# A change to a kernel

A Trainium2 kernel in raw Bass. Each change is traced through the code before it is run; then its result is given, and at the end why.

## The inputs

From the reference program:

~~~python
kernel_name = 'mk_gnn_preln_d4_gnn_r64_570b59'
~~~

The reference program's inputs, by name, type and shape:

~~~text
x: float32 [100000, 64]
src: int32 [25000]
dst: int32 [25000]
edge_attr_32: float32 [25000, 32]
L0_gnn_W_msg_w: float32 [64, 160]
L0_gnn_W_msg_b: float32 [64]
L0_gnn_W_w: float32 [128, 160]
L0_gnn_W_b: float32 [128]
L0_gnn_a: float32 [128, 1]
L1_gnn_fc_w: float32 [64, 64]
L1_gnn_fc_b: float32 [64]
L2_gnn_W1: float32 [64, 64]
L2_gnn_b1: float32 [64]
L2_gnn_W2: float32 [64, 64]
L2_gnn_b2: float32 [64]
L3_gnn_W1: float32 [64, 64]
L3_gnn_b1: float32 [64]
L3_gnn_W2: float32 [64, 64]
L3_gnn_b2: float32 [64]
~~~

## The kernel

This version passes the check below. Parts that the changes do not touch are left out, as marked.

~~~python
from contextlib import ExitStack
import concourse.bass as bass
from concourse import mybir
from concourse.alu_op_type import AluOpType as ALU
F32 = mybir.dt.float32
F16 = mybir.dt.float16
I32 = mybir.dt.int32
U8 = mybir.dt.uint8
ACT = mybir.ActivationFunctionType
AX = mybir.AxisListType
P = 128
N = 100000
E = 25000
F = 64
EF = 32
HQ = 98
TILES = 2 * HQ
HE = HQ * P
EPAD = TILES * P
COLS = TILES * F
ROWS = HE // 256
KP = 64 + ROWS
GP = 4
GROUPS = -(-HQ // GP)
W = GP * P
GT = 4
UR = 1024
NODE_UNITS = -(-N // UR)
HI = 128
LO = 784
HALF = LO // 2
EPS = 1e-5
FAR = 1e30
NOWHERE = float(1 << 20)
BEYOND = 32768.0
LEAD = 12
# ... lines 37 to 45 stand in the diff
    if isinstance(value, int):
        if value <= 0:
            return
# ... lines 49 to 51 left out
def sems(nc, ctx, prefix, names):
# ... lines 53 to 55 left out
    for name, _, ring in (n.partition(":") for n in names.split()):
        if ring == "n":
            out[name] = made(name, (1, 2, 3))
        elif ring:
# ... lines 60 to 63 left out
def one(name, ctx, nc):
    sem = nc.alloc_semaphore(name)
    ctx.phase_sems.append(sem)
# ... lines 67 to 79 left out
def build(nc, A, out):
    with ExitStack() as top:
        def sb(name, shape, dt=F32, ctx=top):
            return ctx.enter_context(nc.sbuf_tensor(name, shape, dt))
        def dram(name, shape, dt=F32):
            return nc.dram_tensor(name, shape, dt).ap()
        bank = [top.enter_context(nc.psum_tensor(f"bank{i}", [P, 512], F32)) for i in range(8)]
        C = dict(
            ident=sb("ident", [P, P]), center=sb("center", [P, P]), mean=sb("mean", [P, P]),
# ... lines 89 to 93 left out
            crossf=sb("crossf", [P, 1]), k_same=sb("k_same", [P, 256]), k_prod=sb("k_prod", [P, 256]),
            r_open=sb("r_open", [1, KP]), r_nopen=sb("r_nopen", [1, KP]),
            same=sb("same", [P, HE], U8), keep=sb("keep", [P, COLS]))
# ... lines 97 to 103 stand in the diff
        K = dict(nc=nc, A=A, out=out, bank=bank, C=C, D=D, sb=sb)
        with ExitStack() as early:
            C.update(
# ... lines 107 to 121 left out
def index_phase(K, outer):
    nc, A, C, D, bank = K["nc"], K["A"], K["C"], K["D"], K["bank"]
    H = dict(
# ... lines 125 to 128 left out
        xin=K["sb"]("xin", [P, XRING, 2 * W], F32, outer))
# ... lines 130 to 132 left out
    with Phase(nc) as ctx:
        def sb(name, shape, dt=F32):
            return ctx.enter_context(nc.sbuf_tensor(name, shape, dt))
# ... lines 136 to 162 left out
        with nc.Block() as block:
# ... lines 164 to 166 left out
            def _(v):
# ... lines 168 to 277 left out
                for o, at, rows_ in ((C["v_s"], 256, F), (C["v_d"], 257, F), (C["v_e"], 258, EF)):
                    for i in range(2):
                        part = slice(i * rows_, i * rows_ + rows_)
# ... lines 281 to 361 left out
            def _(pe):
# ... lines 363 to 399 left out
                pe.matmul(bank[7][0:2, 260:260 + P], half[:, :], C["mean"][:, :], start=True, stop=True) \
# ... lines 401 to 412 left out
def gather_tile(eng, dest, table, bound, index):
    return eng.indirect_dma_start(out=dest, out_offset=None, in_=table,
                                  in_offset=bass.IndirectOffsetOnAxis(ap=index, axis=0),
                                  bounds_check=bound, oob_is_err=False)
def fetch_node_rows(eng, A, C, H, bound, i):
# ... lines 418 to 420 left out
    t = 2 * GP * g + j
    index, sem = (C["dst"], H["landed"]["xd_in"][k]) if target else (C["src"], H["landed"]["xs_in"][k])
    gather_tile(eng, H["xin"][:, k, target * w + j * F:target * w + j * F + F], A["x"], bound, index[:, t:t + 1]) \
# ... lines 424 to 430 stand in the diff
        def sb(name, shape, dt=F32):
            return ctx.enter_context(nc.sbuf_tensor(f"fr_{name}", shape, dt))
        s_hi, s_lo = sb("s_hi", [P, R, HI], F16), sb("s_lo", [P, R, LO], F16)
# ... lines 434 to 437 left out
        xin = H["xin"]
        cent, square, hh = sb("cent", [P, 2 * W]), sb("square", [P, 2 * W]), sb("hh", [P, 2, 2 * W])
        mean, var, lnv, rstd = (sb(a, [P, 16]) for a in ("mean", "var", "lnv", "rstd"))
        h1T, hdT, eT = sb("h1T", [P, W]), sb("hdT", [P, W]), sb("eT", [F, W])
        x2 = sb("x2", [P, 2, W])
        xu, ucent, usq = sb("xu", [P, 3, 2 * W]), sb("ucent", [P, 2 * W]), sb("usq", [P, 2 * W])
        umean, uvar, ulnv, urstd = (sb(a, [P, 16]) for a in ("umean", "uvar", "ulnv", "urstd"))
        edge, logit = sb("edge", [P, 2, W // 2]), sb("logit", [2, 2, W])
        s = sems(nc, ctx, "fr", "zeroed hot far hot_d counted tabled logged rooted stored looked kx2:2 kxd:4 kh:2 x2 edges:2 "
                 "mean cent squared var lnv rstd hh h1_t hd_t e_t h1T hdT e0T e1T msg logits msg_out logit_out klog:2 "
                 "u_in:3 u_kept:3 umean ucent usq uvar ulnv urstd uh u_x2")
        s.update(H["landed"])
        def w_of(g):
            return pairs_of(g) * P
        def tiles(g):
            return 2 * pairs_of(g)
        def rows3(a, g):
            return a[:, 0:2 * w_of(g)].rearrange("p (t f) -> p t f", f=F)
        def of_group(a, g):
            return a[:, g * W:g * W + w_of(g)]
        def wide(col, g):
            t = 2 * tiles(g)
            return col[:, 0:t].rearrange("p (t o) -> p t o", o=1).broadcast_to([P, t, F])
        def landed(g):
            return 16 * sum(tiles(j) for j in range(g + 1) if j % XR == g % XR)
# ... lines 463 to 466 left out
        def counts(g):
            first = LEAD + g * SHARED
            return range(first, min(first + SHARED // 2, TILES)), range(first + SHARED // 2, min(first + SHARED, TILES))
        last_count = -(-(TILES - LEAD) // SHARED) - 1
        with nc.Block() as block:
            @block.sync
            def _(sp):
                def load_edges(g):
# ... lines 475 to 479 left out
                    at = EPAD - g * W - m * P
                    sp.dma_start(e[:, 0:m, 0, :], A["edge_attr_32"][g * W:g * W + m * P, :]
                                 .rearrange("(q p) f -> p q f", p=P)).then_inc(s["edges"][k], 16)
                    if g > 0:
                        sp.dma_start(e[:, 0:m, 1, :], A["edge_attr_32"][at:at + m * P, :]
                                     .rearrange("(q p) f -> p q f", p=P)).then_inc(s["edges"][k], 16)
                    else:
                        whole = (E - at) // P
                        sp.dma_start(e[:, 0:whole, 1, :], A["edge_attr_32"][at:at + whole * P, :]
                                     .rearrange("(q p) f -> p q f", p=P)).then_inc(s["edges"][k], 16)
                        sp.dma_start(e[0:E - at - whole * P, whole, 1, :], A["edge_attr_32"][at + whole * P:E, :]) \
                            .then_inc(s["edges"][k], 16)
                def load_units(g):
# ... lines 493 to 499 stand in the diff
                def keep_units(g):
                    sp.wait_ge(s["u_x2"], g + 1)
                    sp.dma_start(D["nx"][:, 2 * g * W:2 * g * W + 2 * W], xu[:, g % 3, :]).then_inc(s["u_kept"][g % 3], 16)
                def keep_rows(g):
                    k, w = g % XR, w_of(g)
                    sp.wait_ge(s["xd_in"][k], landed(g))
                    sp.dma_start(of_group(D["res"][0], g), xin[:, k, w:2 * w]).then_inc(s["kxd"][k], 16)
                def keep_h(g):
                    sp.wait_ge(s["hh"], g + 1)
                    sp.dma_start(of_group(D["local"][0], g), hh[:, g % 2, 0:w_of(g)]).then_inc(s["kh"][g % 2], 16)
                    sp.wait_ge(s["x2"], g + 1)
                    sp.dma_start(of_group(D["lx"], g), x2[:, g % 2, 0:w_of(g)]).then_inc(s["kx2"][g % 2], 16)
                def keep_logits(g):
                    sp.wait_ge(s["logit_out"], g + 1)
                    m = w_of(g) // 256
                    for h in range(2):
                        sp.dma_start(C["k_logit"][64 * h + 2 * g:64 * h + 2 * g + m, :],
                                     logit[h:h + 1, g % 2, 0:w_of(g)].rearrange("o (c k) -> o c k", k=256)) \
# ... lines 518 to 522 left out
                for t in range(n + 2):
# ... lines 524 to 529 left out
                    if 0 <= t - 1 < un:
                        keep_units(t - 1)
                    if t + 2 < un:
                        load_units(t + 2)
                    if t == last_count + 2:
                        sp.wait_ge(s["tabled"], 4)
                        sp.wait_ge(s["rooted"], 2)
                        sp.dma_start(D["table"].rearrange("(p m l) c -> p m l c", m=2, p=HI), tab[:, :, :, :]) \
# ... lines 538 to 543 left out
                for k in range(3):
                    sp.wait_ge(s["u_kept"][k], (un - k + 2) // 3 * 16)
# ... lines 546 to 550 left out
            def _(gp):
                bound, bound_t = limit(gp, "x_limit", N), limit(gp, "table_limit", HI * LO)
# ... lines 553 to 559 left out
                for t in range(LOOK_FRONT):
                    gather_tile(gp, C["found"][:, t, :], D["table"], bound_t, C["look"][:, t:t + 1]) \
# ... lines 562 to 564 left out
            def _(pe):
                def count(t):
# ... lines 567 to 569 left out
                    for m in range(2):
                        part = slice(m * HALF, m * HALF + HALF)
# ... lines 572 to 626 left out
            def _(act):
# ... lines 628 to 650 left out
                def deviations(g):
                    t, w = 2 * tiles(g), 2 * w_of(g)
                    act.wait_ge(s["cent"], g + 1)
                    act.activation(square[:, 0:w], cent[:, 0:w], ACT.Square).then_inc(s["squared"], 1)
                    if g < un:
                        unit_squares(g)
                    act.wait_ge(s["var"], g + 1)
                    act.activation(lnv[:, 0:t], var[:, 0:t], ACT.Ln, bias=C["eps"][:, 0:1], scale=1.0 / F) \
                        .then_inc(s["lnv"], 1)
                    act.wait_ge(s["lnv"], g + 1)
                    act.activation(rstd[:, 0:t], lnv[:, 0:t], ACT.Exp, scale=-0.5).then_inc(s["rstd"], 1)
                def unit_squares(g):
                    act.wait_ge(s["ucent"], g + 1)
                    act.activation(usq[:, :], ucent[:, :], ACT.Square).then_inc(s["usq"], 1)
                def unit_deviations(g):
# ... lines 666 to 669 left out
                    act.activation(urstd[:, :], ulnv[:, :], ACT.Exp, scale=-0.5).then_inc(s["urstd"], 1)
# ... lines 671 to 682 left out
                for t in range(n + 1):
# ... lines 684 to 695 left out
                    if t == last_count + 1:
# ... lines 697 to 699 left out
                        act.activation(tab[:, :, :, 1], deg[:, :, :], ACT.Exp, scale=-0.5).then_inc(s["rooted"], 1)
            @block.vector
            def _(v):
# ... lines 703 to 711 left out
                def center(g):
# ... lines 713 to 715 left out
                    v.tensor_reduce(mean[:, 0:2 * tiles(g)], rows3(x, g), AX.X, ALU.add).then_inc(s["mean"], 1)
                    v.wait_ge(s["mean"], g + 1)
                    v.scalar_tensor_tensor(rows3(cent, g), wide(mean, g), -1.0 / F, rows3(x, g), ALU.mult, ALU.add) \
                        .then_inc(s["cent"], 1)
# ... lines 720 to 725 left out
                def variance(g):
                    v.wait_ge(s["squared"], g + 1)
                    v.tensor_reduce(var[:, 0:2 * tiles(g)], rows3(square, g), AX.X, ALU.add).then_inc(s["var"], 1)
                def normalise(g):
                    k = g % 2
                    v.wait_ge(s["rstd"], g + 1)
                    if g >= 2:
                        v.wait_ge(s["h1_t"], g - 1)
                        v.wait_ge(s["hd_t"], g - 1)
                        v.wait_ge(s["kh"][k], g // 2 * 16)
                    v.scalar_tensor_tensor(rows3(hh[:, k, :], g), rows3(cent, g), 0.0, wide(rstd, g), ALU.max, ALU.mult) \
                        .then_inc(s["hh"], 1)
                    v.wait_ge(s["hh"], g + 1)
                    if g >= 2:
                        v.wait_ge(s["kx2"][k], g // 2 * 16)
                    v.tensor_tensor(x2[:, k, 0:w_of(g)], xin[:, g % XR, 0:w_of(g)], hh[:, k, 0:w_of(g)], ALU.add) \
                        .then_inc(s["x2"], 1)
# ... lines 743 to 786 left out
def softmax_phase(K):
    nc, C, D, bank = K["nc"], K["C"], K["D"], K["bank"]
    with Phase(nc) as ctx:
        def sb(name, shape, dt=F32):
            return ctx.enter_context(nc.sbuf_tensor(f"sm_{name}", shape, dt))
# ... lines 792 to 801 left out
        with nc.Block() as block:
            @block.vector
            def _(v):
# ... lines 805 to 859 left out
                forward("sum", total, C["k_same"], weight, C["r_open"], C["k_prod"], (ALU.mult, ALU.add))
# ... lines 861 to 863 left out
                mark["att"] = n[0]
            @block.tensor
            def _(pe):
                eye, one_ = C["ident"][0:KP, 0:KP], unit[0:1, 0:1]
                def row(name, a, at):
                    pe.wait_ge(s["v"], mark[name])
                    pe.matmul(bank[0][0:1, 0:KP], a[0:KP, at:at + 1], eye, start=True, stop=True).then_inc(s["pe"], 1)
                def column(name, a, at, to):
                    pe.wait_ge(s["v"], mark[name])
                    pe.matmul(bank[to][0:KP, 0:1], a[0:1, at:at + KP], one_, start=True, stop=True) \
                        .then_inc(s["pe"], 1)
                for up, down, a, b in (("peak", "top", peak, top), ("sum", "share", total, share)):
# ... lines 876 to 881 left out
            def _(act):
                act.wait_ge(s["v"], mark["shifted"])
                act.activation(weight[0:KP, :], weight[0:KP, :], ACT.Exp).then_inc(s["act"], 1)
            @block.gpsimd
            def _(gp):
                bound_t = limit(gp, "table_limit_s", HI * LO)
                for t in range(LOOK_FRONT, LOOK_FRONT + LOOK_SOFT):
                    gather_tile(gp, C["found"][:, t, :], D["table"], bound_t, C["look"][:, t:t + 1]) \
# ... lines 890 to 892 left out
            def _(sp):
                for h in range(2):
                    sp.dma_start(C["same"][F * h:F * h + F, :], D["same"][h:h + 1, :].broadcast_to([F, HE])) \
                        .then_inc(s["stored"], 16)
                sp.wait_ge(s["v"], mark["att"])
                for h in range(2):
# ... lines 899 to 907 stand in the diff
        def sb(name, r, shape=W):
            return ctx.enter_context(K["nc"].sbuf_tensor(f"node_{name}", [P, r, shape], F32))
        self.x_in, self.x2, self.res, self.x3 = sb("x_in", 3), sb("x2", 2), sb("res", 2), sb("x3", 3)
        self.h1, self.cent = sb("h1", 1), sb("cent", 1)
# ... lines 912 to 914 left out
        self.square, self.std = sb("square", 3), sb("std", 2)
        self.mean, self.var, self.lnv, self.rstd = (sb(a, 1, 8) for a in ("mean", "var", "lnv", "rstd"))
        self.s = sems(K["nc"], ctx, "node", "loaded:3 turned x2 res x3 y x4 outT out_rows stored:4 centered:n "
                      "squared:n var:n std:n rstd:n h:n conv1:n act:n conv2:n local_t:4 local_rows:4 mean1 cent1 x2_rows")
    def rows_of(self, a, u):
        first = min((u - LOCALS) * UR, N - UR)
        return a[first:first + UR, :].rearrange("(p r) f -> p r f", r=UR // P)
    def loads(self, u):
        return 16 * (u // 3 + 1)
def node_sync(K, nd, sp):
    s, n, D = nd.s, UNITS, K["D"]
    def load(u):
        need(sp, s["turned"], u - 2)
# ... lines 928 to 935 stand in the diff
                .then_inc(s["loaded"][u % 3], 16)
    def keep_local(kind, u):
        w = pairs_of(u) * P
        sp.wait_ge(s["local_rows"][kind], u + 1)
        sp.dma_start(D["local"][LOCAL_ROWS[kind]][:, u * W:u * W + w], nd.rows[:, kind, 0:w]) \
            .then_inc(s["stored"][kind], 16)
    def write(u):
        i = u - LOCALS
        sp.wait_ge(s["out_rows"], i + 1)
        if u == n - 1:
            sp.wait_ge(s["stored"][(i - 1) % 4], 16 * (LOCALS + (i - 1) // 4 + 1))
        sp.dma_start(nd.rows_of(K["out"], u), nd.rows[:, i % 4, :].rearrange("p (r f) -> p r f", f=F)) \
            .then_inc(s["stored"][i % 4], 16)
    def keep(t):
        if 0 <= t - 4 < LOCALS:
            keep_local(0, t - 4)
            keep_local(2, t - 4)
        if 0 <= t - 6 < LOCALS:
            keep_local(1, t - 6)
            keep_local(3, t - 6)
    def tick(t):
        if t + 2 < n:
            load(t + 2)
        if LOCALS <= t - 7 < n:
            write(t - 7)
    return load, keep, tick
def node_tensor(K, nd, pe):
    s, n, C, bank = nd.s, UNITS, K["C"], K["bank"]
    def local(u):
        return 0 <= u < LOCALS
    def node(u):
        return LOCALS <= u < n
# ... lines 968 to 975 left out
    def variance(i, u):
        pe.wait_ge(s["squared"][i], u + 1)
        pe.matmul(bank[4][:, :], C["mean"][:, :], nd.square[:, i - 1, :], start=True, stop=True) \
            .then_inc(s["var"][i], 1)
# ... lines 980 to 987 left out
    def first(t):
# ... lines 989 to 995 left out
        if local(t - 3):
            if local(t - 6):
                pe.wait_ge(s["local_rows"][3], t - 5)
            elif local(t - 4):
# ... lines 1000 to 1003 left out
    def second(t):
        if node(t - 6):
            if t - 2 < n:
                pe.wait_ge(s["x2"], t - 1)
            else:
                pe.wait_ge(s["out_rows"], t - 6 - LOCALS)
            pe.wait_ge(s["x4"], t - 5 - LOCALS)
            turn(nd.x4[:, (t - 6) % 2, :], s["outT"])
        if 0 <= t - 5 < n:
            if node(t - 6):
                pe.wait_ge(s["y"], t - 5 - LOCALS)
# ... lines 1015 to 1028 left out
        if 0 <= t - 1 < n:
            u = t - 1
            if node(t - 6):
                pe.wait_ge(s["out_rows"], t - 5 - LOCALS)
            elif local(t - 5):
                pe.wait_ge(s["local_rows"][1], t - 4)
            elif local(t - 3):
                pe.wait_ge(s["local_rows"][0], t - 2)
            elif local(t - 6):
# ... lines 1038 to 1047 stand in the diff
    def third(t):
        if 0 <= t - 3 < n:
            center(3, nd.x3[:, (t - 3) % 3, :], s["x3"], t - 3)
# ... lines 1051 to 1062 left out
    return first, second, third
def node_scalar(K, nd, act):
    s, n, C, bank = nd.s, UNITS, K["C"], K["bank"]
    def local(u):
        return 0 <= u < LOCALS
    def log_var(i, u):
        act.wait_ge(s["var"][i], u + 1)
# ... lines 1070 to 1072 left out
    def deviation(i, u):
        act.wait_ge(s["std"][i], u + 1)
        act.activation(nd.std[:, i - 2, :], nd.std[:, i - 2, :], ACT.Exp, scale=-0.5).then_inc(s["rstd"][i], 1)
    def relu(i, u):
# ... lines 1077 to 1081 left out
        elif u > LOCALS:
            act.wait_ge(s["conv2"][3], u - LOCALS)
        act.activation(nd.act[i][:, 0, :], bank[5 if i == 2 else 1][:, :], ACT.Relu, bias=C["bias"][:, 2 * i - 4:2 * i - 3]) \
            .then_inc(s["act"][i], 1)
    def squares(i, u):
        act.wait_ge(s["centered"][i], u + 1)
# ... lines 1088 to 1097 stand in the diff
        act.wait_ge(s["std"][1], i + 1)
        act.activation(nd.rstd[:, 0, :], nd.lnv[:, 0, :], ACT.Exp, scale=-0.5).then_inc(s["rstd"][1], 1)
    def local_copy(kind, u):
# ... lines 1101 to 1108 left out
    def rest(t):
# ... lines 1110 to 1113 left out
        if LOCALS <= t - 6 < n:
            i = t - 6 - LOCALS
            act.wait_ge(s["outT"], i + 1)
            act.wait_ge(s["stored"][i % 4], 16 * (LOCALS + i // 4))
# ... lines 1118 to 1120 left out
        if 0 <= t - 4 < n:
            log_var(3, t - 4)
        if local(t - 5):
# ... lines 1124 to 1130 stand in the diff
            act.wait_ge(s["turned"], u + 1)
            need(act, s["centered"][2], u - 1)
            need(act, s["res"], u - 1)
# ... lines 1134 to 1140 stand in the diff
        if 0 <= t - 1 < n:
            squares(2, t - 1)
        if local(t - 5):
            local_copy(3, t - 5)
    return begin, rest
def node_vector(K, nd, v):
    s, n, C, bank = nd.s, UNITS, K["C"], K["bank"]
    def rows3(a):
        return a.rearrange("p (t f) -> p t f", f=F)
    def wide(col):
        return col[:, 0, :].rearrange("p (t o) -> p t o", o=1).broadcast_to([P, 8, F])
    def normalise(i, u):
        v.wait_ge(s["rstd"][i], u + 1)
        h = nd.h[i][:, u % 2, :]
        need(v, s["conv1"][i], u - 1)
        if 0 <= u - 2 < LOCALS:
            v.wait_ge(s["local_t"][i - 2], u - 1)
# ... lines 1158 to 1165 stand in the diff
            v.scalar_tensor_tensor(rows3(nd.cent[:, 0, :]), wide(nd.mean), -1.0 / F, x, ALU.mult, ALU.add) \
                .then_inc(s["cent1"], 1)
    def tail(t):
        if 0 <= t - 2 < n:
            u = t - 2
            h = normalise(2, u)
# ... lines 1172 to 1174 left out
        if 0 <= t - 3 < n:
            u = t - 3
            v.wait_ge(s["conv2"][2], u + 1)
            v.wait_ge(s["res"], u + 1)
            need(v, s["centered"][3], u - 2)
            v.scalar_tensor_tensor(nd.x3[:, u % 3, :], bank[5][:, :], C["bias"][:, 1:2], nd.res[:, u % 2, :],
# ... lines 1181 to 1188 stand in the diff
            v.wait_ge(s["conv2"][3], i + 1)
            v.wait_ge(s["h"][3], u + 1)
            v.scalar_tensor_tensor(nd.y[:, 0, :], bank[1][:, :], C["bias"][:, 3:4], nd.h[3][:, u % 2, :],
                                   ALU.add, ALU.add).then_inc(s["y"], 1)
            v.wait_ge(s["y"], i + 1)
            v.wait_ge(s["x3"], u + 1)
# ... lines 1195 to 1202 stand in the diff
            v.wait_ge(s["h"][1], i + 1)
# ... lines 1204 to 1227 stand in the diff
    with Phase(nc) as ctx:
        def sb(name, r, shape=W):
            return ctx.enter_context(nc.sbuf_tensor(f"mn_{name}", [P, r, shape], F32))
        nd = Nodes(K, ctx)
        ring, aux, rin = sb("ring", R), sb("aux", 2), sb("rin", 3)
# ... lines 1233 to 1239 stand in the diff
        val, none, partn, hi = (sb(a, 1, TILES) for a in ("val", "none", "partn", "hi"))
        vi = ctx.enter_context(nc.sbuf_tensor("mn_vi", [P, TILES], I32))
        wi = ctx.enter_context(nc.sbuf_tensor("mn_wi", [P, TILES], I32))
        carry = ctx.enter_context(nc.sbuf_tensor("mn_carry", [1, P], F32))
# ... lines 1244 to 1246 left out
        s = sems(nc, ctx, "mn", "filled:4 kv_in:2 aux_in:2 res_in:3 x_kept:3 fetched:4 spread gs turned total joined fcol_in:2 scaled product "
                 "mixed back part x mean cent squared var lnv rstd h row res stored h_kept:2 sent looked late late_pe so_kept")
        def w_of(g):
            return pairs_of(g) * P
        def tiles(g):
            return 2 * pairs_of(g)
        def rows3(a, g):
            return a[:, 0:w_of(g)].rearrange("p (t f) -> p t f", f=F)
        def of_group(a, g):
            return a[:, g * W:g * W + w_of(g)]
        def group3(a, g):
            return of_group(a, g).rearrange("p (t f) -> p t f", f=F)
        def wide(col, g, at=0):
            return col[:, at:at + tiles(g)].rearrange("p (t o) -> p t o", o=1).broadcast_to([P, tiles(g), F])
        def scale(col, g):
            return wide(col, g, 2 * GP * g)
# ... lines 1263 to 1270 stand in the diff
            return STAGES.index(st) * n + g
        def norm_at(st, g):
            return NORMS.index(st) * n + g
        def x_at(st, g):
            return "ABDF".index(st) * n + g
        def evicted(eng, st, g):
            if st in "CE":
                eng.wait_ge(s["row"], at(st, g) - n + 1)
            elif st == "B":
                eng.wait_ge(s["part"], g + 1)
            else:
                eng.wait_ge(s["x"], x_at(st, g) + 1)
        def turn(i, first):
            return (i - first) // R + 1
        def gathers(i):
            return 16 * sum(tiles(j % n) for j in range(n, i + 1) if j % R == i % R)
        def h_uses(i, k):
            return sum(1 for j in range(i) if j % 2 == k and order[j][0] in "AD")
        with nc.Block() as block:
            @block.vector
            def _(v):
                def gather_sum(st, g):
                    i = at(st, g)
                    k = i % R
                    w = w_of(g)
# ... lines 1296 to 1301 left out
                    if st == "B":
                        v.tensor_tensor(rows3(ring[:, k, :], g), rows3(ring[:, k, :], g), scale(C["osc"], g), ALU.mult) \
# ... lines 1304 to 1306 left out
                def scan(st, g):
                    i = at(st, g)
                    w = w_of(g)
# ... lines 1310 to 1319 left out
                    v.tensor_tensor_scan(total[:, i % 2, 0:w], of_group(C["same"], g), source,
                                         0.0 if g == 0 else total[:, 1 - i % 2, W - 1:W], ALU.mult, ALU.add) \
                        .then_inc(s["total"], 1)
                    if g == n - 1:
# ... lines 1324 to 1327 left out
                        v.wait_ge(s["joined"], 2 * STAGES.index(st) + 1)
                        v.tensor_tensor(end[0:F, :], end[0:F, :], tmp[0:F, 0, 0:1], ALU.add).then_inc(s["joined"], 1)
                    if st in "CDEF":
                        j = i - 2 * n
                        v.wait_ge(s["total"], i + 1)
                        if g == n - 1:
                            v.wait_ge(s["joined"], 2 * STAGES.index(st) + 2)
                        v.wait_ge(s["fcol_in"][i % 2], 32 * (j // 2 + 1))
                        v.wait_ge(s["product"], i - n)
                        v.tensor_tensor(scaled[:, 0, 0:w], total[:, i % 2, 0:w], fcol[:, i % 2, 0:w], ALU.mult) \
                            .then_inc(s["scaled"], 1)
                def center(st, g, xin):
# ... lines 1340 to 1346 stand in the diff
                    w = w_of(g)
                    out = bank[7]
                    v.wait_ge(s["back"], i + 1)
                    if st in "CE":
                        v.tensor_tensor(group3(keep, g), rows3(out, g), scale(C["f2m"], g), ALU.mult) \
# ... lines 1352 to 1354 left out
                    if st == "A":
# ... lines 1356 to 1361 left out
                        center(st, g, rows3(x[:, g % 3, :], g))
                        return
                    source = out
                    if st == "B":
                        v.tensor_tensor(rows3(part[:, 0, :], g), rows3(out, g), scale(C["fB"], g), ALU.mult) \
                            .then_inc(s["part"], 1)
                        v.wait_ge(s["part"], g + 1)
                        source = part[:, 0, :]
                    v.wait_ge(s["res_in"][r % 3], 16 * (r // 3 + 1))
                    if st in "BD":
# ... lines 1372 to 1375 left out
                        center(st, g, rows3(x[:, k, :], g))
# ... lines 1377 to 1380 left out
                    v.tensor_tensor(part[:, 0, 0:w], out[:, 0:w], aux[:, g % 2, 0:w], ALU.add).then_inc(s["x"], 1)
                    v.wait_ge(s["x"], r + 1)
                    v.scalar_tensor_tensor(of_group(keep, g), part[:, 0, 0:w], 0.0, rin[:, r % 3, 0:w],
                                           ALU.max, ALU.add).then_inc(s["row"], 1)
                def variance(st, g):
                    v.wait_ge(s["squared"], norm_at(st, g) + 1)
                    v.tensor_reduce(var[:, 0, 0:tiles(g)], rows3(square[:, 0, :], g), AX.X, ALU.add) \
                        .then_inc(s["var"], 1)
                def normalise(st, g):
                    i = norm_at(st, g)
                    w = w_of(g)
                    v.wait_ge(s["rstd"], i + 1)
# ... lines 1393 to 1399 stand in the diff
                        v.tensor_tensor(group3(keep, g), rows3(hb, g), scale(C["f2m"], g), ALU.mult) \
                            .then_inc(s["row"], 1)
                    if st != "D":
                        v.tensor_tensor(x[:, i % 3, 0:w], x[:, i % 3, 0:w], hb[:, 0:w], ALU.add).then_inc(s["res"], 1)
                done, asked = [0], [0]
                def link(ins):
                    done[0] += 1
                    ins.then_inc(s["late"], 1)
                    v.wait_ge(s["late"], done[0])
# ... lines 1409 to 1411 left out
                def late():
# ... lines 1413 to 1416 left out
                    mark["osc"] = done[0]
# ... lines 1418 to 1427 left out
                    mark["addr"] = done[0]
# ... lines 1429 to 1432 left out
                    mark["scan"] = done[0]
# ... lines 1434 to 1436 left out
                    mark["carry"] = done[0]
# ... lines 1438 to 1442 left out
                    mark["carried"] = done[0]
# ... lines 1444 to 1446 left out
                    mark["so"] = done[0]
# ... lines 1448 to 1452 left out
                for i, (st, g) in enumerate(order):
# ... lines 1454 to 1460 left out
                    if st in NORMS and g > 0:
                        variance(st, g - 1)
# ... lines 1463 to 1471 stand in the diff
                            normalise(st, g)
                    for t in ticks[i]:
                        if g == n - 1 or t > ticks[i][0]:
                            head(t)
                        tail(t)
                    if i == LATE:
                        late()
            @block.sync
            def _(sp):
                def fill(st, g):
                    i = at(st, g)
# ... lines 1483 to 1489 left out
                    layer = STAGES.index(st) - 1
                    if layer and g == 0:
                        kind = LOCAL_ROWS.index(layer)
                        sp.wait_ge(nd.s["stored"][kind], 16 * LOCALS)
                    sp.dma_start(ring[:, k, 0:w_of(g)], of_group(D["local"][layer], g)).then_inc(s["filled"][k], 16)
                def fill_kv(st, g):
                    i = at(st, g)
                    if st in "CDEF":
                        if i >= 2 * n + 2:
                            sp.wait_ge(s["scaled"], i - 2 * n - 1)
                        for half in range(2):
                            sp.dma_start(fcol[half * F:half * F + F, i % 2, 0:w_of(g)],
                                         of_group(D["f2"], g)[half:half + 1, :].broadcast_to([F, w_of(g)])) \
# ... lines 1503 to 1511 left out
                    sp.dma_start(kv[:, i % 2, 0:w_of(g)], of_group(D["att"] if st == "A" else D["so"], g)) \
                        .then_inc(s["kv_in"][i % 2], 16)
                def fill_late(st, g):
                    if st == "F":
                        sp.wait_ge(s["x"], x_at("F", g - 2) + 1 if g >= 2 else x_at("D", n - 1) + 1)
                        sp.dma_start(aux[:, g % 2, 0:w_of(g)], of_group(D["h3"], g)).then_inc(s["aux_in"][g % 2], 16)
                    if st in "ABDF":
                        r = x_at(st, g)
                        if r >= 3:
                            before = "ABDF"[(r - 3) // n], (r - 3) % n
                            if before[0] == "F":
                                sp.wait_ge(s["row"], at(*before) - n + 1)
# ... lines 1524 to 1528 left out
                        sp.dma_start(rin[:, r % 3, 0:w_of(g)], of_group(D["res"]["ABDF".index(st)], g)) \
                            .then_inc(s["res_in"][r % 3], 16)
                def store(st, g):
                    i = at(st, g)
                    if st == "A":
                        sp.wait_ge(s["h"], norm_at(st, g) + 1)
                        sp.dma_start(of_group(D["rows"][0], g), h[:, i % 2, 0:w_of(g)]) \
                            .then_inc(s["h_kept"][i % 2], 16)
                    elif st != "F":
                        sp.wait_ge(s["row"], at(st, g) - n + 1)
                        sp.dma_start(of_group(D["rows"][STAGES.index(st)], g), of_group(keep, g)) \
                            .then_inc(s["stored"], 16)
                    if st in NORMS:
                        r = norm_at(st, g)
                        if st == "D":
                            sp.wait_ge(s["x"], x_at(st, g) + 1)
                        else:
                            sp.wait_ge(s["res"], r + 1)
                        sp.dma_start(of_group(D["res"][NORMS.index(st) + 1], g), x[:, r % 3, 0:w_of(g)]) \
                            .then_inc(s["x_kept"][r % 3], 16)
                    if st == "D":
                        sp.dma_start(of_group(D["h3"], g), h[:, i % 2, 0:w_of(g)]) \
                            .then_inc(s["h_kept"][i % 2], 16)
                load, keep_local, tick = node_sync(K, nd, sp)
                fill_kv(*order[0])
                fill_kv(*order[1])
                fill_late(*order[0])
                load(0)
                load(1)
                for i, (st, g) in enumerate(order):
                    if g < n - 1:
                        for t in ticks[i]:
                            keep_local(t)
                    if i + R - 1 < len(order):
                        fill(*order[i + R - 1])
                    if st == "A" and g < n - 2:
# ... lines 1565 to 1571 stand in the diff
                            sp.wait_ge(s["h_kept"][0], 16 * h_uses(4 * n, 0))
                            sp.wait_ge(s["h_kept"][1], 16 * h_uses(4 * n, 1))
                        fill_late(*order[i + 1])
                    if g < n - 1:
                        for t in ticks[i]:
                            tick(t)
                    if i == LATE + 1:
# ... lines 1579 to 1582 left out
                    if g == n - 1:
                        store(st, g)
                        if i + 1 < len(order):
                            fill_kv(*order[i + 1])
                        for t in ticks[i]:
# ... lines 1588 to 1590 left out
            def _(gp):
                bound_t = limit(gp, "table_limit_m", HI * LO)
                bound, bound_o = limit(gp, "slot_limit", EPAD), limit(gp, "out_limit", N)
                def fetch(st, g):
                    i = at(st, g)
                    k = i % R
                    if st == "B" and g == 0:
# ... lines 1598 to 1600 left out
                    elif g == 0:
                        gp.wait_ge(s["stored"], 16 * (i - n))
                    gp.wait_ge(s["filled"][k], 16 * turn(i, n + (k - n) % R))
                    for j in range(tiles(g)):
                        t = 2 * GP * g + j
                        gather_tile(gp, ring[:, k, j * F:j * F + F], flat(D["rows"][STAGES.index(st) - 1]), bound,
                                    C["addr"][:, t:t + 1]).then_inc(s["fetched"][k], 16)
                def send(g):
                    gp.wait_ge(s["row"], at("F", g) - n + 1)
                    for j in range(tiles(g)):
# ... lines 1611 to 1615 left out
                for t in range(TILES - late_looks, TILES):
                    gather_tile(gp, C["found"][:, t, :], D["table"], bound_t, C["look"][:, t:t + 1]) \
                        .then_inc(s["looked"], 16)
                for st, g in order[n:]:
                    fetch(st, g)
                for k in range(4):
                    gp.wait_ge(nd.s["stored"][k], 16 * (LOCALS + (NODE_UNITS - k + 3) // 4))
# ... lines 1623 to 1626 left out
            def _(pe):
                weights = dict(B=C["fc"][:, :], C=C["wconv"][:, 0, :], D=C["wconv"][:, 1, :], E=C["wconv"][:, 2, :],
                               F=C["wconv"][:, 3, :])
                first, second, third = node_tensor(K, nd, pe)
# ... lines 1631 to 1636 left out
                def turn_rows(i, g):
                    pe.wait_ge(s["gs"], i + 1)
                    if i > n:
                        pe.wait_ge(s["mixed"], i - n)
# ... lines 1641 to 1658 left out
                def back(i, st, g):
# ... lines 1660 to 1664 left out
                    else:
                        pe.wait_ge(s["mixed"], i - n + 1)
                        source = mixed[:, 0, :]
                    if i >= 1:
                        evicted(pe, *order[i - 1])
# ... lines 1670 to 1689 left out
                for i, (st, g) in enumerate(order):
                    if st == "A" and g == 0:
                        spread(i, w_of(g))
                    if st in "CEF" or st in "BD" and (g == 0 or not ticks[i - 1]):
# ... lines 1694 to 1696 left out
                    if st == "A" and g < n - 1:
                        spread(i + 1, w_of(g + 1))
                    if g < n - 1:
                        for t in ticks[i][:1]:
                            first(t)
# ... lines 1702 to 1705 left out
                    for t in ticks[i]:
                        if g == n - 1 or t > ticks[i][0]:
                            first(t)
                        second(t)
                        if st in "BD" and g < n - 1 and t == ticks[i][0]:
                            turn_rows(i + 1, g + 1)
                        if st == "A" and g < n - 1 and t == ticks[i][0]:
                            back(i, st, g)
                        third(t)
                    if st == "A" and g < n - 1 and not ticks[i]:
                        back(i, st, g)
                    if i == LATE:
                        late()
            @block.scalar
            def _(act):
                act.preload_act_table_set("natural_log_exp_and_others")
# ... lines 1722 to 1728 stand in the diff
                    act.activation(lnv[:, 0, 0:tiles(g)], var[:, 0, 0:tiles(g)], ACT.Ln, bias=C["eps"][:, 0:1],
                                   scale=1.0 / F).then_inc(s["lnv"], 1)
                    act.wait_ge(s["lnv"], i + 1)
                    act.activation(rstd[:, 0, 0:tiles(g)], lnv[:, 0, 0:tiles(g)], ACT.Exp, scale=-0.5) \
                        .then_inc(s["rstd"], 1)
                def mix(i, st, g):
                    act.wait_ge(s["product"], i - n + 1)
                    w, layer = w_of(g), "CDEF".find(st)
                    if st == "B":
                        act.activation(mixed[:, 0, 0:w], bank[6][:, 0:w], ACT.Copy).then_inc(s["mixed"], 1)
                    else:
                        act.activation(mixed[:, 0, 0:w], bank[6][:, 0:w], ACT.Relu if st in "CE" else ACT.Identity,
                                       bias=C["bias"][:, layer:layer + 1]).then_inc(s["mixed"], 1)
                for i, (st, g) in enumerate(order):
                    if st == "A" and g > 0:
                        squares(norm_at(st, g - 1), g - 1)
                    if g < n - 1:
                        for t in ticks[i][:1]:
                            begin(t)
                    if st in "BD" and g > 0:
                        squares(norm_at(st, g - 1), g - 1)
                    if st in "BD":
                        mix(i, st, g)
                    if st in NORMS and g > 0:
# ... lines 1753 to 1755 left out
                    if st in NORMS and g == n - 1:
                        squares(norm_at(st, g), g)
                        deviation(norm_at(st, g), g)
                    for t in ticks[i]:
                        if g == n - 1 or t > ticks[i][0]:
# ... lines 1761 to 1765 left out
def kernel(**inputs):
# ... lines 1767 to 1777 left out
    out = nc.dram_tensor("out_0_dram", (N, F), F32, kind="ExternalOutput").ap()
# ... lines 1779 to 1781 left out
~~~

## The check

Each version is built for the chip and then run in the instruction-level simulator with its race detector on. The run must end, and the outputs must be finite and agree with the reference within bounds. A version can fail by a data race, a semaphore race, a deadlock, NaN or inf, wrong values, a read of memory that it has not written, or a refusal by the build. The simulator fills memory that was never written with NaN and refuses most reads of bytes that still belong to an earlier tile.

## Change 1, to the kernel above

~~~diff
--- before.py
+++ after.py
@@ -37,9 +37,36 @@
 SHARED = 8
 XRING = 4
 EARLY = 24
-EARLY_UNITS = 50
+LOCALS = GROUPS
+UNITS = LOCALS + NODE_UNITS
 LOOK_FRONT = 8
 LOOK_SOFT = 14
+STAGES = "ABCDEF"
+NORMS = "ABD"
+TICKS = UNITS + 7
+SHARE = dict(A=1.0, B=0.72, C=1.0, D=0.72, E=1.0, F=1.05)
+GAP = dict(A=2, B=2, C=2, D=2, E=2, F=0)
+QUIET = dict(A=3, B=3, C=3, D=3, E=3, F=4)
+LATE = 20
+def node_ticks(order):
+    table, due, done = [], 0.0, 0
+    for st, g in order:
+        if g == GROUPS - 1:
+            due += GAP[st]
+        elif g < GROUPS - QUIET[st]:
+            due += SHARE[st]
+        upto = TICKS if (st, g) == ("F", GROUPS - 5) else min(int(due), TICKS)
+        table.append(range(done, upto))
+        done = upto
+    return table
+ORDER = [(st, g) for st in STAGES for g in range(GROUPS)]
+TICKS_OF = node_ticks(ORDER)
+AHEAD = [t for (st, g), ticks in zip(ORDER, TICKS_OF) for t in ticks if st in "BD" and LOCALS <= t < UNITS]
+AHEAD = AHEAD[:len(AHEAD) // 2 * 2]
+def own_norm(t):
+    return LOCALS <= t < UNITS and t not in AHEAD
+def norms_until(t):
+    return sum(own_norm(u) for u in range(t))
 def pairs_of(g):
     return min(GP, HQ - g * GP)
 def need(eng, sem, value, cap=None):
@@ -97,7 +124,7 @@
         D = dict(
             table=dram("node_table", (HI * LO, 2)),
             same=dram("same_rows", (2, HE), U8), so=dram("so_rows", (2, HE)), f2=dram("f2_rows", (2, HE)),
-            att=dram("att_rows", (2, HE)), lx=dram("source_rows", (P, COLS)), nx=dram("node_rows_2", (P, EARLY_UNITS * W)),
+            att=dram("att_rows", (2, HE)), lx=dram("source_rows", (P, COLS)), nx=dram("node_rows_2", (P, len(AHEAD) * W)),
             local=[dram(f"local{i}", (P, COLS)) for i in range(5)],
             rows=[dram(f"slot_rows{i}", (P, COLS)) for i in range(5)],
             res=[dram(f"res{i}", (P, COLS)) for i in range(4)], h3=dram("h3_rows", (P, COLS)))
@@ -424,7 +451,7 @@
         .then_inc(sem, 16)
 def front_phase(K, H):
     nc, A, C, D, bank = K["nc"], K["A"], K["C"], K["D"], K["bank"]
-    n, un = GROUPS, EARLY_UNITS // 2
+    n, un = GROUPS, len(AHEAD) // 2
     R, RH, XR = 4, 16, XRING
     with Phase(nc) as ctx:
         ctx.phase_sems.extend(H["held"])
@@ -493,7 +520,7 @@
                     if g >= 3:
                         sp.wait_ge(s["u_kept"][g % 3], g // 3 * 16)
                     for j in range(2):
-                        first = (2 * g + j) * UR
+                        first = min((AHEAD[2 * g + j] - LOCALS) * UR, N - UR)
                         sp.dma_start(unit_rows(xu[:, g % 3, j * W:j * W + W]),
                                      A["x"][first:first + UR, :].rearrange("(p r) f -> p r f", r=UR // P)) \
                             .then_inc(s["u_in"][g % 3], 16)
@@ -899,9 +926,6 @@
                     sp.dma_start(D["att"][h:h + 1, :].rearrange("o (c k) -> (o c) k", k=256),
                                  share[64 * h:64 * h + ROWS, :]).then_inc(s["stored"], 16)
                 sp.wait_ge(s["stored"], 64)
-LOCALS = GROUPS
-UNITS = LOCALS + NODE_UNITS
-HEADED = LOCALS + EARLY_UNITS
 LOCAL_ROWS = (1, 3, 2, 4)
 class Nodes:
     def __init__(self, K, ctx):
@@ -928,8 +952,8 @@
         if u < LOCALS:
             w = pairs_of(u) * P
             sp.dma_start(nd.x_in[:, u % 3, 0:w], D["lx"][:, u * W:u * W + w]).then_inc(s["loaded"][u % 3], 16)
-        elif u < HEADED:
-            at = (u - LOCALS) * W
+        elif u in AHEAD:
+            at = AHEAD.index(u) * W
             sp.dma_start(nd.x_in[:, u % 3, :], D["nx"][:, at:at + W]).then_inc(s["loaded"][u % 3], 16)
         else:
             sp.dma_start(nd.x_in[:, u % 3, :].rearrange("p (r f) -> p r f", f=F), nd.rows_of(K["A"]["x"], u)) \
@@ -1038,10 +1062,10 @@
                 pe.wait_ge(s["local_rows"][3], t - 5)
             elif t >= 2:
                 pe.wait_ge(s["x2"], t - 1)
-            if u < HEADED:
+            if not own_norm(u):
                 pe.wait_ge(s["loaded"][u % 3], nd.loads(u))
             else:
-                pe.wait_ge(s["x2_rows"], u - HEADED + 1)
+                pe.wait_ge(s["x2_rows"], norms_until(u) + 1)
             turn(nd.x_in[:, u % 3, :], s["turned"])
         if node(t - 5):
             conv2(3, t - 5)
@@ -1088,10 +1112,10 @@
         need(act, s["var"][i], u)
         act.activation(nd.square[:, i - 1, :], bank[i][:, :], ACT.Square).then_inc(s["squared"][i], 1)
     def row_squares(u):
-        act.wait_ge(s["cent1"], u - HEADED + 1)
+        act.wait_ge(s["cent1"], norms_until(u) + 1)
         act.activation(nd.square[:, 0, :], nd.cent[:, 0, :], ACT.Square).then_inc(s["squared"][1], 1)
     def row_deviation(u):
-        i = u - HEADED
+        i = norms_until(u)
         act.wait_ge(s["var"][1], i + 1)
         act.activation(nd.lnv[:, 0, :], nd.var[:, 0, :], ACT.Ln, bias=C["eps"][:, 0:1], scale=1.0 / F) \
             .then_inc(s["std"][1], 1)
@@ -1124,7 +1148,7 @@
             local_copy(1, t - 5)
         if 0 <= t - 4 < n:
             deviation(3, t - 4)
-        if HEADED <= t < n:
+        if own_norm(t):
             row_squares(t)
         if 0 <= t - 1 < n:
             u = t - 1
@@ -1134,7 +1158,7 @@
             act.activation(nd.x2[:, u % 2, :], bank[0][:, :], ACT.Copy).then_inc(s["x2"], 1)
         if 0 <= t - 3 < n:
             squares(3, t - 3)
-        if HEADED <= t < n:
+        if own_norm(t):
             row_deviation(t)
         if local(t - 3):
             local_copy(2, t - 3)
@@ -1158,8 +1182,8 @@
         v.scalar_tensor_tensor(h, bank[i][:, :], 0.0, nd.std[:, i - 2, :], ALU.max, ALU.mult).then_inc(s["h"][i], 1)
         return h
     def head(t):
-        if HEADED <= t < n:
-            i, x = t - HEADED, rows3(nd.x_in[:, t % 3, :])
+        if own_norm(t):
+            i, x = norms_until(t), rows3(nd.x_in[:, t % 3, :])
             v.wait_ge(s["loaded"][t % 3], nd.loads(t))
             v.tensor_reduce(nd.mean[:, 0, :], x, AX.X, ALU.add).then_inc(s["mean1"], 1)
             v.wait_ge(s["mean1"], i + 1)
@@ -1181,8 +1205,8 @@
                                    ALU.add, ALU.add).then_inc(s["x3"], 1)
         if 0 <= t - 4 < n:
             normalise(3, t - 4)
-        if HEADED <= t < n:
-            v.wait_ge(s["squared"][1], t - HEADED + 1)
+        if own_norm(t):
+            v.wait_ge(s["squared"][1], norms_until(t) + 1)
             v.tensor_reduce(nd.var[:, 0, :], rows3(nd.square[:, 0, :]), AX.X, ALU.add).then_inc(s["var"][1], 1)
         if LOCALS <= t - 5 < n:
             u, i = t - 5, t - 5 - LOCALS
@@ -1195,8 +1219,8 @@
             need(v, s["outT"], i - 1)
             v.scalar_tensor_tensor(nd.x4[:, u % 2, :], nd.y[:, 0, :], 0.0, nd.x3[:, u % 3, :],
                                    ALU.max, ALU.add).then_inc(s["x4"], 1)
-        if HEADED <= t < n:
-            i = t - HEADED
+        if own_norm(t):
+            i = norms_until(t)
             v.wait_ge(s["rstd"][1], i + 1)
             v.scalar_tensor_tensor(rows3(nd.h1[:, 0, :]), rows3(nd.cent[:, 0, :]), 0.0, wide(nd.rstd),
                                    ALU.max, ALU.mult).then_inc(s["h"][1], 1)
@@ -1204,24 +1228,6 @@
             v.tensor_tensor(nd.x_in[:, t % 3, :], nd.x_in[:, t % 3, :], nd.h1[:, 0, :], ALU.add) \
                 .then_inc(s["x2_rows"], 1)
     return head, tail
-STAGES = "ABCDEF"
-NORMS = "ABD"
-TICKS = UNITS + 7
-SHARE = dict(A=1.0, B=0.72, C=1.0, D=0.72, E=1.0, F=1.05)
-GAP = dict(A=2, B=2, C=2, D=2, E=2, F=0)
-QUIET = dict(A=3, B=3, C=3, D=3, E=3, F=4)
-LATE = 20
-def node_ticks(order):
-    table, due, done = [], 0.0, 0
-    for st, g in order:
-        if g == GROUPS - 1:
-            due += GAP[st]
-        elif g < GROUPS - QUIET[st]:
-            due += SHARE[st]
-        upto = TICKS if (st, g) == ("F", GROUPS - 5) else min(int(due), TICKS)
-        table.append(range(done, upto))
-        done = upto
-    return table
 def main_phase(K):
     nc, A, C, D, bank = K["nc"], K["A"], K["C"], K["D"], K["bank"]
     R = 4
@@ -1233,7 +1239,7 @@
         scaled, fcol = sb("scaled", 1), sb("fcol", 2)
         kv = ctx.enter_context(nc.sbuf_tensor("mn_kv", [2, 2, W], F32))
         total, h = sb("total", 2), sb("h", 2)
-        mixed, cent, part, square, x = sb("mixed", 1), sb("cent", 1), sb("part", 1), sb("square", 1), sb("x", 3)
+        mixed, cent, part, square, x = sb("mixed", 1), sb("cent", 2), sb("part", 1), sb("square", 1), sb("x", 3)
         mean, var, lnv, rstd = (sb(a, 1, 8) for a in ("mean", "var", "lnv", "rstd"))
         tmp = sb("tmp", 1, 2)
         pad, scales, sums = sb("pad", 2, P), sb("scales", 1, 256), sb("sums", 1, 256)
@@ -1263,8 +1269,7 @@
         def flat(a):
             return a.rearrange("p (t f) -> (p t) f", f=F)
         n = GROUPS
-        order = [(st, g) for st in STAGES for g in range(n)]
-        ticks = node_ticks(order)
+        order, ticks = ORDER, TICKS_OF
         late_looks = TILES - LOOK_FRONT - LOOK_SOFT
         mark = {}
         def at(st, g):
@@ -1340,7 +1345,7 @@
                     i = norm_at(st, g)
                     v.tensor_reduce(mean[:, 0, 0:tiles(g)], xin, AX.X, ALU.add).then_inc(s["mean"], 1)
                     v.wait_ge(s["mean"], i + 1)
-                    v.scalar_tensor_tensor(rows3(cent[:, 0, :], g), wide(mean[:, 0, :], g), -1.0 / F, xin,
+                    v.scalar_tensor_tensor(rows3(cent[:, i % 2, :], g), wide(mean[:, 0, :], g), -1.0 / F, xin,
                                            ALU.mult, ALU.add).then_inc(s["cent"], 1)
                 def finish(st, g):
                     i = at(st, g)
@@ -1393,7 +1398,7 @@
                     if st == "D" or st == "A" and g >= 2:
                         v.wait_ge(s["h_kept"][at(st, g) % 2], 16 * h_uses(at(st, g), at(st, g) % 2))
                     hb = h[:, at(st, g) % 2, :]
-                    v.scalar_tensor_tensor(rows3(hb, g), rows3(cent[:, 0, :], g), 0.0, wide(rstd[:, 0, :], g),
+                    v.scalar_tensor_tensor(rows3(hb, g), rows3(cent[:, i % 2, :], g), 0.0, wide(rstd[:, 0, :], g),
                                            ALU.max, ALU.mult).then_inc(s["h"], 1)
                     v.wait_ge(s["h"], i + 1)
                     if st in "BD":
@@ -1463,9 +1468,13 @@
                     if g < n - 1:
                         for t in ticks[i][:1]:
                             head(t)
-                    if st in NORMS and g > 0:
+                    if st in "BD" and g > 0:
                         normalise(st, g - 1)
+                    if st == "A" and g > 1:
+                        normalise(st, g - 2)
                     if g == n - 1:
+                        if st == "A":
+                            normalise(st, g - 1)
                         finish(st, g)
                         if st in NORMS:
                             variance(st, g)
@@ -1565,7 +1574,9 @@
                         fill_kv(*order[i + 2])
                     elif st != "A" and g < n - 1:
                         fill_kv(*order[i + 1])
-                    if g > 0:
+                    if st == "A" and g > 1:
+                        store(*order[i - 2])
+                    if g > 0 and (st != "A" or g == n - 1):
                         store(*order[i - 1])
                     if i + 1 < len(order):
                         if order[i + 1] == ("F", 0):
@@ -1722,7 +1733,7 @@
                 begin, rest = node_scalar(K, nd, act)
                 def squares(i, g):
                     act.wait_ge(s["cent"], i + 1)
-                    act.activation(square[:, 0, 0:w_of(g)], cent[:, 0, 0:w_of(g)], ACT.Square) \
+                    act.activation(square[:, 0, 0:w_of(g)], cent[:, i % 2, 0:w_of(g)], ACT.Square) \
                         .then_inc(s["squared"], 1)
                 def deviation(i, g):
                     act.wait_ge(s["var"], i + 1)
~~~

### Trace

1. Hunks in order.
- Constants: EARLY_UNITS is removed. STAGES to node_ticks move up, and AHEAD, own_norm and norms_until are new.
- D["nx"] becomes len(AHEAD)*W columns wide.
- front_phase: `un = len(AHEAD) // 2`, and `first` in load_units goes through AHEAD.
- HEADED is removed. node_sync's load, PE's turn wait, row_squares, row_deviation, head and tail use AHEAD, own_norm or norms_until. This touches x_in, cent1, x2_rows, squared[1], var[1] and rstd[1].
- main_phase: mn_cent goes from 1 to 2 slots, indexed by `i % 2` in center, normalise and squares. order and ticks become globals.
- Vector loop: stage A's normalise lags one further group.
- Sync loop: stage A's store lags one further group.

2. Tick table. GROUPS = 25, NODE_UNITS = 98, UNITS = 123, TICKS = 130. Stage A adds 22 x 1.0 plus 2, so due = 24 and its ticks are 0..23. B adds 15.84 + 2, due 41.84, ticks 24..40. C reaches 65.84, ticks 41..64. D reaches 83.68, ticks 65..82. E reaches 107.68, ticks 83..106. F takes 107..129. AHEAD is 25..40 (16 ticks) plus 65..82 (18 ticks), 34 in all and already even. So un = 17, and 64 units norm themselves.

3. Is each prepared unit read from where it was written? load_units(g) fetches AHEAD[2g+j], with row start min((u-25)*1024, N-1024), the same formula as rows_of. keep_units(g) writes columns 2gW to 2gW+2W. The load reads at AHEAD.index(u)*W. For u = 65, the index is 16, so column 8192; it was written by g = 8, j = 0, row 40960. The last, u = 82, has index 33, from g = 16, j = 1. The mapping agrees. Closing waits: (17-k+2)//3 gives 6, 6, 5, and slots 0, 1, 2 hold 6, 6, 5 stores. Some un-dependent lines of the front loops are left out; the printed ones guard with `g < un`, `0 <= t - 1 < un` and `t + 2 < un`.

4. Do the interleaved counters stay dense? norms_until(41) = 0, norms_until(64) = 23, norms_until(83) = 24, norms_until(122) = 63. Head, row_squares, variance, row_deviation and PE all use the same number, so mean1, cent1, squared[1], var[1], rstd[1], h[1] and x2_rows climb by one per own unit. At u = 65 PE waits on loaded instead, and at 83 it expects x2_rows >= 25, which is that unit's own add. The single nd.cent is rewritten by head only after tail waited h[1] >= i+1. x_in's next load needs turned, which follows x2_rows. These places hold.

5. Definitions: LOCALS, UNITS and STAGES now come before every use. LOCALS needs GROUPS and UNITS needs NODE_UNITS, both earlier. mn_cent grows by 2 KiB per partition. The main-phase total cannot be formed from the printed allocations.

6. Stage A on the Vector queue. Lines 1454-1460 are left out, but center(g-1) must come before variance(g-1), since variance waits on squares of cent. Iteration g of A then runs variance(g-1), head, and now `if st == "A" and g > 1: normalise(st, g - 2)`. For g = 10: variance(9), then normalise(8). In the last iteration, g = 24: variance(23), normalise(22), normalise(23), finish(24), variance(24), normalise(24).

7. cent under that lag: center(9) writes slot 1 while normalise(8) reads slot 0. center(10), in the next iteration, writes slot 0 after `v.wait_ge(s["h"], i + 1)` of normalise(8). Its earlier reader squares(8) finished before variance(8). At the A/B border, A24 uses slot 0 and B0 (i = 25) slot 1. Two slots cover it.

8. What else must live until the late normalise? It reads `wide(rstd[:, 0, :], g)`. The allocation is `mean, var, lnv, rstd = (sb(a, 1, 8) ...)`, still one slot. Does anything hold back the next write of rstd? ScalarE's deviation(i, g) is fully printed: `act.wait_ge(s["var"], i + 1)`, Ln into lnv, `act.wait_ge(s["lnv"], i + 1)`, Exp into `rstd[:, 0, 0:tiles(g)]`. It has no wait on h. Before the change, normalise(g-1) preceded variance(g) on Vector and ended its read with a wait on h, so var >= i+1 implied that the previous read was done.

9. With numbers, g = 10: Vector issues variance(9), so var reaches 10. It then waits rstd >= 9, already met by deviation(8), and reads rstd for group 8. ScalarE in iteration 10 runs squares(9), begin(t), then deviation(9), whose wait var >= 10 is met by variance(9), ahead of that read. The Exp for group 9 and the Vector read for group 8 touch the same 8 columns with no edge between them.

10. Could begin(t) supply the edge? It belongs to tick t, and Vector's tail(t) comes only after normalise; head(t) for t < 25 emits nothing. Iteration 22 has no tick at all, since A's share stops at g < 22. There ScalarE goes from squares(21) towards deviation(21), while Vector has variance(21) then normalise(20). At g = 24, deviation(23) likewise faces normalise(22), with begin skipped by `if g < n - 1`. Lines 1753-1755 around the deviation call are left out; an h wait there would be a cover, and the earlier schedule had no need of one.

11. Does the race also threaten values? If Exp(9) lands first, group 8 is scaled by group 9's deviations. If the Vector read starts first, results may be right, yet the pair stays unordered. The Trainium skill's architecture overview states that engines are independent and ordered only through semaphores, so instruction timing gives no order.

12. mean and var after the lag: mean is consumed inside center before act's squares can proceed. var(9) is written after Vector waited squared >= 10, and ScalarE reaches squares(9) only after deviation(8), whose Ln read var(8) and whose later Exp waits lnv. These hold.

13. Stores: sync iteration g stores A(g-2). normalise(g), issued in iteration g+2, needs h_kept from store(g-2), issued in iteration g. x ring: finish(g) in iteration g+1 needs the store of g-3, issued in iteration g-1. The last trip stores 22, 23 and then 24. No cycle appears in the printed waits.

14. Weighing: the node-norm redistribution and the doubled cent hold. The single rstd slot, rewritten by deviation(g-1) while normalise(g-2) still has to read it, has no ordering semaphore on any schedule the printed lines allow. Wrong values are only possible beside it. The forecast is that the race detector reports a ScalarE write against a Vector read of mn_rstd in stage A.

Verdict before the run: it fails with a data race (chance of passing: 8 in 100).

### Result

The version failed with a data race.

~~~text
RaceCondition: Single-core race (core 0)
WRITE(mn_rstd) without proper synchronization with prior op READ(mn_rstd) which is DVE instruction #990, but this WRITE is only synchronized with DVE instructions through #989.
Prior Instruction I-6888 : DVE TensorScalarPtr wait:S[mn_rstd]>=1 out=[dt.float32@mn_h_set:[[1024, 128], [1, 512]]] in=[dt.float32@mn_cent_set:[[1024, 128], [1, 512]], 0, dt.float32@mn_rstd_set:[[8, 128], [1, 8], [0, 64]]] op0=AluOpType.max reverse0=False op1=AluOpType.mult reverse1=False apply_transpose=False is_tensor_scalar_addr=False is_scalar_tensor_tensor=True is_tensor_tensor_scan=False negate_second_output=False  update:S[mn_h]++1
Current Instruction I-23063 : ACT Activation wait:S[mn_lnv]>=2 out=[dt.float32@mn_rstd_set:[[8, 128], [1, 8]]] in=[dt.float32@mn_lnv_set:[[8, 128], [1, 8]], 0, -0.5, 0] func=ActivationFunctionType.Exp  update:S[mn_rstd]++1
~~~

## Trying a fix

Steps 8 and 9 found this. The Exp waiting `mn_lnv` >= 2 is `deviation` of group 1; DVE #990 is `normalise` of group 0. The lagged `normalise` set it off. A second `mn_rstd` slot preserves the lag; restoring the old order would undo it.

~~~diff
--- before.py
+++ after.py
@@ -1241,5 +1241,6 @@
         total, h = sb("total", 2), sb("h", 2)
         mixed, cent, part, square, x = sb("mixed", 1), sb("cent", 2), sb("part", 1), sb("square", 1), sb("x", 3)
-        mean, var, lnv, rstd = (sb(a, 1, 8) for a in ("mean", "var", "lnv", "rstd"))
+        mean, var, lnv = (sb(a, 1, 8) for a in ("mean", "var", "lnv"))
+        rstd = sb("rstd", 2, 8)
         tmp = sb("tmp", 1, 2)
         pad, scales, sums = sb("pad", 2, P), sb("scales", 1, 256), sb("sums", 1, 256)
@@ -1399,5 +1400,5 @@
                         v.wait_ge(s["h_kept"][at(st, g) % 2], 16 * h_uses(at(st, g), at(st, g) % 2))
                     hb = h[:, at(st, g) % 2, :]
-                    v.scalar_tensor_tensor(rows3(hb, g), rows3(cent[:, i % 2, :], g), 0.0, wide(rstd[:, 0, :], g),
+                    v.scalar_tensor_tensor(rows3(hb, g), rows3(cent[:, i % 2, :], g), 0.0, wide(rstd[:, i % 2, :], g),
                                            ALU.max, ALU.mult).then_inc(s["h"], 1)
                     v.wait_ge(s["h"], i + 1)
@@ -1741,5 +1742,5 @@
                                    scale=1.0 / F).then_inc(s["lnv"], 1)
                     act.wait_ge(s["lnv"], i + 1)
-                    act.activation(rstd[:, 0, 0:tiles(g)], lnv[:, 0, 0:tiles(g)], ACT.Exp, scale=-0.5) \
+                    act.activation(rstd[:, i % 2, 0:tiles(g)], lnv[:, 0, 0:tiles(g)], ACT.Exp, scale=-0.5) \
                         .then_inc(s["rstd"], 1)
                 def mix(i, st, g):
~~~

Exp i now overwrites the slot that `normalise` i-2 read. That read ends with a wait on `h` before `variance` i, whose `var` the Exp's chain awaits, so the reuse is ordered; the A/B border alternates too. The single `lnv` stays covered, since `variance` i waits for a square issued after Exp i-1. The cost is 32 bytes per partition. A second fault in left-out lines remains possible, but a pass is likely. Chance of passing: 84 in 100.

The patched version passed the check.

It was not run on a chip. The patch cures the fault: the Exp and the delayed read now use different slots, and reuse is ordered by `var`. No wait is added and no part of the change is given up. That `lnv` stays covered rests partly on the left-out lines around the `deviation` call, and the pass agrees.

## Why change 1 failed

The deciding rule is that engines are ordered only by semaphores. It comes from the Trainium skill's architecture overview, and the message agrees. In the version before the change, `normalise` of group g-1 preceded `variance` of group g and followed its read with `v.wait_ge(s["h"], i + 1)`, so ScalarE's `var` wait covered the read. A chip can be harmed too: group 0 could be scaled by group 1's deviations (not run).

The trace in hindsight. The forecast was right. Steps 8 and 9 decided it, and the message shows their pattern eight groups earlier in the stage, for groups 1 and 0 instead of 9 and 8. Recounted: ticks 0..23, 24..40, 41..64, 65..82; 34 units in `AHEAD`; 64 that norm themselves.

Steps 6, 7 and 13 place `center` and `finish` through left-out lines, and steps 9 and 10 place `deviation` in the same way. The result settles step 10's doubt, since no h wait covered the Exp. Step 13's lags hold up to group 22 for `normalise` and up to group 23 for `finish`; the last ones are all issued in iteration 24, as step 6 says. The patched version keeps the moved node norms, the doubled `cent` and the lagged stores, and the check finds no fault in them.

To carry over. When a consumer is moved later, check every buffer it reads, not only the one that was given a second slot, and check whether the next write of each is still ordered after the delayed read.
